# A change to a kernel

A Trainium2 kernel in Tile. Each change is traced through the code before it is run; then its result is given, and at the end why.

## The inputs

From the reference program:

~~~python
kernel_name = 'mk_recurrent_d2_jaxref_r8_8e7c6c'
~~~

The reference program's inputs, by name, type and shape:

~~~text
L0_attn_x: float32 [1, 2048, 128]
L0_attn_Wq: float32 [128, 128]
L0_attn_bq: float32 [128]
L0_attn_Wk: float32 [128, 128]
L0_attn_bk: float32 [128]
L0_attn_Wv: float32 [128, 128]
L0_attn_bv: float32 [128]
L0_ffn_Wqkv: float32 [384, 128]
L0_ffn_bqkv: float32 [384]
L0_ffn_Wo: float32 [128, 128]
L0_ffn_bo: float32 [128]
L0_ffn_g1: float32 [128]
L0_ffn_be1: float32 [128]
L0_ffn_g2: float32 [128]
L0_ffn_be2: float32 [128]
L0_ffn_Wg: float32 [8, 128]
L0_ffn_W1: float32 [8, 128, 512]
L0_ffn_b1: float32 [8, 512]
L0_ffn_W2: float32 [8, 512, 128]
L0_ffn_b2: float32 [8, 128]
L1_attn_W_qkv: float32 [128, 384]
L1_attn_W_out: float32 [128, 128]
L1_ffn_g1: float32 [128]
L1_ffn_g2: float32 [128]
L1_ffn_Wq: float32 [128, 128]
L1_ffn_Wkc: float32 [32, 128]
L1_ffn_Wvc: float32 [32, 128]
L1_ffn_Wo: float32 [128, 128]
L1_ffn_Wr: float32 [8, 128]
L1_ffn_expert_bias: float32 [8]
L1_ffn_sW1: float32 [128, 128]
L1_ffn_sW2: float32 [128, 128]
L1_ffn_sW3: float32 [128, 128]
L1_ffn_eW1: float32 [8, 128, 128]
L1_ffn_eW2: float32 [8, 128, 128]
L1_ffn_eW3: float32 [8, 128, 128]
~~~

## The kernel

This version passes the check below. Parts that the changes do not touch are left out, as marked.

~~~python
import math
from contextlib import ExitStack
import numpy as np
import concourse.bass as bass
import concourse.tile as tile
from concourse import mybir
from concourse.masks import make_identity
from concourse._compat import with_exitstack
F32 = mybir.dt.float32
F32R = mybir.dt.float32r
I32 = mybir.dt.int32
U8 = mybir.dt.uint8
AF = mybir.ActivationFunctionType
ALU = mybir.AluOpType
AX = mybir.AxisListType
PSUM = bass.MemoryType.PSUM
P = 128
T = 2048
NT = T // P
G = 4
NG = NT // G
GW = G * P
E = 8
FC = 4
H0 = 4
DK = P // H0
H1 = 16
HD = P // H1
CS = 64
NC = T // CS
GC = GW // CS
KR = 3 * DK + 2
FILL = "c13 s0 c1 s1 c1 z0 c1 z1 c1 z2 c1 S0 f0 f1 f2 c2 f0 f1 f2 c2 f0 f0 f1 c1 f2 f1 f2 c2 p4 f0 c1 p4 f1 c1 p4 f2 c1 p3 c1 p3 c1 p3 c1 p3 c1 p3 c1 p3 c1 c100 z3 S3 f3 p4 f3 p4 f3 p4 f3 p4 f3 k2 p4 c1000"
NS = NT + E - 1
SLOTS = NS * P
WROW = 2 * FC * P + FC + P
WAHEAD = 3
NEG = -1.0e38
PACKS = {
    "gate0": [("wv", P), ("woT", P), ("wgT", E), ("bv", 1), ("g1", 1), ("be1", 1)],
    "attn0": [("wqT", P), ("wkT", P), ("wvT", P), ("bq", 1), ("bk", 1)],
    "layer1": [
        ("wqkv", 3 * P), ("wout", P), ("wqT", P), ("wkcT", 3 * DK), ("wvcT", DK), ("woT", P),
        ("wrT", E), ("eb", E), ("g1", 1), ("g2", 1),
    ],
}
ROWS = [("bo", P), ("g1", P), ("be1", P), ("g2", P), ("be2", P), ("bv", P)]
@with_exitstack
def two_layers(ctx: ExitStack, tc: tile.TileContext, a: dict, out: bass.AP):
    nc = tc.nc
    consts = ctx.enter_context(tc.tile_pool(name="consts", bufs=1))
    weights = ctx.enter_context(tc.tile_pool(name="weights", bufs=1))
    keep = ctx.enter_context(tc.tile_pool(name="keep", bufs=1))
    small = ctx.enter_context(tc.tile_pool(name="small", bufs=4))
    dram = ctx.enter_context(tc.tile_pool(name="dram", bufs=1, space=bass.MemoryType.DRAM))
    ps_av = ctx.enter_context(tc.tile_pool(name="ps_av", bufs=1, space=PSUM))
    ps_ck = ctx.enter_context(tc.tile_pool(name="ps_ck", bufs=6, space=PSUM))
    xs = keep.tile([P, NT, P], F32, tag="xs", name="xs")
    x_in = a["x"].rearrange("(n p) d -> p n d", p=P)
    def load_x(g):
        sl = slice(g * G, (g + 1) * G)
        nc.sync.dma_start(xs[:, sl, :], x_in[:, sl, :])
    c0s, l0s = ExitStack(), ExitStack()
    c0 = c0s.enter_context(tc.tile_pool(name="c0", bufs=1))
    l0 = l0s.enter_context(tc.tile_pool(name="l0", bufs=1, side="right"))
    def pack(name, eng, pool):
        parts = PACKS[name]
        t = pool.tile([P, sum(w for _, w in parts)], F32, tag=name, name=name)
        eng.dma_start(t, a[name])
        lo = 0
        out = {}
        for part, w in parts:
            out[part] = t[:, lo : lo + w]
            lo += w
        return out
    load_x(0)
    wg0 = pack("gate0", nc.scalar, l0)
    load_x(1)
    rows_t = c0.tile([P, sum(w for _, w in ROWS)], F32, tag="rows", name="rows")
    nc.scalar.dma_start(rows_t, a["rows"].partition_broadcast(P))
    rows, lo = {}, 0
    for name, w in ROWS:
        rows[name] = rows_t[:, lo : lo + w]
        lo += w
    load_x(2)
    wa0 = pack("attn0", nc.scalar, l0)
    load_x(3)
    ident = consts.tile([P, P], F32, tag="ident", name="ident")
    make_identity(nc, ident)
    causal = consts.tile([P, P], F32, tag="causal", name="causal")
    nc.gpsimd.memset(causal, 0.0)
    nc.gpsimd.affine_select(
        out=causal, in_=causal, compare_op=ALU.is_ge, fill=NEG, base=0,
        pattern=[[-1, P]], channel_multiplier=1,
    )
    before_t = consts.tile([P, P], F32, tag="before_t", name="before_t")
    nc.gpsimd.memset(before_t, 1.0)
    nc.gpsimd.affine_select(
        out=before_t, in_=before_t, compare_op=ALU.is_gt, fill=0.0, base=0,
        pattern=[[1, P]], channel_multiplier=-1,
    )
    ones_t = consts.tile([P, P], F32, tag="ones_t", name="ones_t")
    nc.vector.memset(ones_t, 1.0)
    rev = consts.tile([P, E], F32, tag="rev", name="rev")
    for e in range(E):
        nc.gpsimd.memset(rev[:, e : e + 1], float(E - e))
    part_i = consts.tile([P, 1], I32, tag="part_i", name="part_i")
    part_f = consts.tile([P, 1], F32, tag="part_f", name="part_f")
    nc.gpsimd.iota(part_i, pattern=[[0, 1]], base=0, channel_multiplier=1)
    nc.vector.tensor_copy(part_f, part_i)
    first_i = consts.tile([P, NS], I32, tag="first_i", name="first_i")
    first_f = consts.tile([P, NS], F32, tag="first_f", name="first_f")
    nc.gpsimd.iota(first_i, pattern=[[P, NS]], base=0, channel_multiplier=0)
    nc.vector.tensor_copy(first_f, first_i)
    def evac(i, dst, src):
        if i % 2 == 0:
            nc.vector.tensor_copy(dst, src)
        else:
            nc.scalar.copy(dst, src)
    def at_once(gen):
        while True:
            try:
                next(gen)
            except StopIteration as end:
                return end.value
    def turns(gen, n):
        for _ in range(n):
            if next(gen, "end") == "end":
                break
    clock, later = [0], []
    def after(n, piece):
        later.append((clock[0] + n, piece))
    def tick():
        clock[0] += 1
        due = [x for x in later if x[0] <= clock[0]]
        later[:] = [x for x in later if x[0] > clock[0]]
        for _, piece in due:
            piece()
    def moments(src, tiles, name):
        mv = small.tile([P, len(tiles), 2], F32, tag="mv", name=f"mv_{name}", bufs=6)
        for i, n in enumerate(tiles):
            st = small.tile([P, 6], F32, tag="st", name=f"st_{name}_{n}")
            nc.vector.bn_stats(st, src[:, n, :P])
            nc.vector.bn_aggr(mv[:, i, :], st)
        return mv
    def rsqrt(ve, name):
        shape = [P, ve.shape[1]]
        vh = small.tile(shape, F32, tag="rs_vh", name=f"vh_{name}")
        t = small.tile(shape, F32, tag="rs_t", name=f"t_{name}")
        r = small.tile(shape, F32, tag="rs_r", name=f"r_{name}", bufs=6)
        nc.vector.tensor_scalar(
            r.bitcast(I32), ve.bitcast(I32), -0.5, float(0x5F3759DF), ALU.mult, ALU.add
        )
        nc.vector.tensor_scalar(vh, ve, -0.5, None, ALU.mult)
        for _ in range(3):
            nc.vector.tensor_tensor(t, r, r, ALU.mult)
            yield
            nc.vector.tensor_tensor(t, t, vh, ALU.mult)
            yield
            nc.vector.scalar_tensor_tensor(r, t, 1.5, r, ALU.add, ALU.mult)
            yield
        return r
    def factors(src, tiles, eps, name):
        mv = moments(src, tiles, name)
        ve = small.tile([P, len(tiles)], F32, tag="rs_ve", name=f"ve_{name}")
        nc.vector.tensor_scalar(ve, mv[:, :, 1], eps, None, ALU.add)
        r = at_once(rsqrt(ve, name))
        mr = small.tile([P, len(tiles)], F32, tag="mr", name=f"mr_{name}", bufs=6)
        nc.vector.scalar_tensor_tensor(mr, mv[:, :, 0], -1.0, r, ALU.mult, ALU.mult)
        return r, mr
    def scale_shift(dst, src, r, mr):
        nc.gpsimd.tensor_scalar(dst, src, r, mr, ALU.mult, ALU.add)
    def bank(name, pool=None, tag="ck"):
        return (pool or ps_ck).tile([P, GW], F32, tag=tag, name=name)
    def scale_shift_by(i, dst, src, r, mr):
        if i % 2 == 0:
            scale_shift(dst, src, r, mr)
        else:
            nc.scalar.activation(dst, src, AF.Identity, bias=mr, scale=r)
    def by_tile(ps):
        return ps.rearrange("p (j d) -> p j d", j=G)
    def transposed(src, g, name):
        tp = bank(f"tp_{name}_{g}")
        for j in range(G):
            nc.tensor.transpose(tp[:, j * P : (j + 1) * P], src[:, g * G + j, :P], ident)
        return tp
    def spread(row, shape=(P, G, P)):
        return row.unsqueeze(1).to_broadcast(list(shape))
    def first_of_largest(v, pool, name, nt=NT):
        mx = pool.tile([P, nt], F32, tag=f"fl_mx{nt}", name=f"flm_{name}", bufs=2)
        oh = pool.tile([P, nt, E], F32, tag=f"fl_oh{nt}", name=f"flo_{name}", bufs=2)
        cm = pool.tile([P, nt], F32, tag=f"fl_cm{nt}", name=f"flc_{name}", bufs=2)
        whole = [P, nt, E]
        nc.vector.tensor_reduce(mx, v, AX.X, ALU.max)
        yield
        nc.vector.tensor_tensor(oh, v, mx.unsqueeze(2).to_broadcast(whole), ALU.is_equal)
        yield
        nc.vector.tensor_tensor(oh, oh, rev.unsqueeze(1).to_broadcast(whole), ALU.mult)
        yield
        nc.vector.tensor_reduce(cm, oh, AX.X, ALU.max)
        yield
        nc.vector.tensor_tensor(oh, oh, cm.unsqueeze(2).to_broadcast(whole), ALU.is_equal)
        yield
        return mx, oh
    def gate_stream(z, s, g, th):
        sl = slice(g * G, (g + 1) * G)
        nc.scalar.activation(th, z[:, sl, :], AF.Tanh, scale=0.5)
        nc.vector.scalar_tensor_tensor(th, th, 1.0, z[:, sl, :], ALU.add, ALU.mult)
        nc.vector.scalar_tensor_tensor(th, th, 0.5, s[:, sl, :], ALU.mult, ALU.mult)
        nc.gpsimd.tensor_tensor(xs[:, sl, :], xs[:, sl, :], th, ALU.add)
    wf = l0.tile([P, P], F32, tag="wf", name="wf")
    bf = l0.tile([P, P], F32, tag="bf", name="bf")
    ps = bank("wf_ps")
    nc.tensor.matmul(ps[:, :P], lhsT=wg0["wv"], rhs=wg0["woT"], start=True, stop=True)
    nc.vector.tensor_tensor(wf, ps[:, :P], ident, ALU.add)
    ps = bank("bf_ps")
    nc.tensor.matmul(
        ps[:, :P], lhsT=wg0["bv"].to_broadcast([P, P]), rhs=wg0["woT"], start=True, stop=True
    )
    nc.vector.tensor_tensor(bf, ps[:, :P], rows["bo"], ALU.add)
    bq_s = l0.tile([P, 1], F32, tag="bq_s", name="bq_s")
    nc.vector.tensor_scalar(bq_s, wa0["bq"], 1.0 / math.sqrt(P), None, ALU.mult)
    xn = l0.tile([P, NT, P], F32, tag="xn", name="xn0")
    xnT = l0.tile([P, T], F32, tag="xnT", name="xnT0")
    y = c0.tile([P, NT, P + 1], F32, tag="y", name="y0")
    yT = l0.tile([P, T], F32, tag="yT", name="yT0")
    lg = l0.tile([P, NT, E], F32, tag="lg", name="lg0")
    qT = c0.tile([P, T], F32, tag="qT", name="qT0")
    kT = c0.tile([P, T], F32, tag="kT", name="kT0")
    val = c0.tile([P, NT, P + 1], F32, tag="val", name="val0")
    s0 = c0.tile([P, NT, P], F32, tag="s0", name="s0")
    nc.gpsimd.memset(val[:, :, P : P + 1], 1.0)
    nc.gpsimd.iota(
        y[:, :, P : P + 1].bitcast(I32), pattern=[[P, NT]], base=0, channel_multiplier=1
    )
    def f_x(lo, hi):
        tiles = list(range(lo, hi))
        r, mr = factors(xs, tiles, 1e-5, f"x0_{lo}")
        for i, n in enumerate(tiles):
            scale_shift_by(n, xn[:, n, :], xs[:, n, :], r[:, i : i + 1], mr[:, i : i + 1])
# ... lines 241 to 255 left out
    def f_yT(g):
        cols = slice(g * GW, (g + 1) * GW)
        nc.scalar.activation(
            yT[:, cols], transposed(y, g, "y0"), AF.Identity, bias=wg0["be1"], scale=wg0["g1"]
        )
    def f_lg(g):
        ps = bank(f"lg0_{g}")
        for j in range(G):
            n = g * G + j
            nc.tensor.matmul(
                ps[:, j * E : (j + 1) * E], lhsT=yT[:, n * P : (n + 1) * P], rhs=wg0["wgT"],
                start=True, stop=True,
            )
        nc.vector.tensor_copy(
            lg[:, g * G : (g + 1) * G, :], ps[:, : G * E].rearrange("p (j e) -> p j e", j=G)
        )
# ... lines 272 to 293 left out
    sorted_in = dram.tile([SLOTS, P + 1], F32, tag="sorted_in", name="sorted_in")
    moe_d = dram.tile([T + SLOTS, P], F32, tag="moe_d", name="moe_d")
    slots = sorted_in.rearrange("(n p) d -> p n d", p=P)
    for lo, hi in ((0, 12), (12, NS)):
        blank = c0.tile([P, 12, P + 1], F32, tag="probs", name=f"blank{lo}", bufs=2)
# ... lines 299 to 312 left out
    cum = l0.tile([P, E * NT + 1], F32, tag="cum", name="cum")
# ... lines 314 to 319 left out
    room = small.tile([P, E], F32, tag="room", name="room")
# ... lines 321 to 324 left out
    ends = small.tile([P, E], F32, tag="ends", name="ends")
    nc.vector.tensor_tensor_scan(ends, ones_t[:, :E], room, 0.0, ALU.mult, ALU.add)
    shift = small.tile([P, E], F32, tag="shift", name="shift")
# ... lines 328 to 330 left out
    place = l0.tile(whole, F32, tag="place", name="place")
# ... lines 332 to 337 left out
    slot = l0.tile([P, NT], I32, tag="slot", name="slot")
    slot_f = small.tile([P, NT], F32, tag="slot_f", name="slot_f")
    nc.vector.tensor_reduce(slot_f, place, AX.X, ALU.add)
    nc.vector.tensor_copy(slot, slot_f)
    def apart(ins, group):
        tc.declare_no_dep(ins.ins, group=group, reason="each writes rows of its own")
        tc.add_to_no_dep_group(group, ins.ins)
# ... lines 345 to 353 left out
    owner = l0.tile([P, NS, E], F32, tag="owner", name="owner")
# ... lines 355 to 358 left out
    owned = small.tile([P, NS], F32, tag="owned", name="owned")
    nc.vector.tensor_reduce(owned, owner, AX.X, ALU.add)
    nc.vector.tensor_scalar(owned, owned, float(E - 1), float(P), ALU.min, ALU.mult)
    wrow = l0.tile([P, NS], I32, tag="wrow", name="wrow")
# ... lines 363 to 365 left out
    def causal_scores(n):
# ... lines 367 to 369 left out
        mx = small.tile([P, NG], F32, tag="mx", name=f"mx{n}")
        pr = c0.tile([P, T], F32, tag="probs", name=f"probs{n}", bufs=2)
# ... lines 372 to 383 left out
        if len(parts) > 1:
            neg = small.tile([P, 1], F32, tag="neg", name=f"neg{n}")
# ... lines 386 to 389 left out
    def causal_close(n, pr):
# ... lines 391 to 393 left out
        def turn(i):
            tp = bank(f"pt{n}_{i}")
            for j, k in enumerate(blocks[i]):
                nc.tensor.transpose(
                    tp[:, j * P : (j + 1) * P], pr[:, k * P : (k + 1) * P], ident
                )
            pt = c0.tile([P, GW], F32, tag="pt", name=f"pts{n}_{i}", bufs=3)
            w = len(blocks[i]) * P
            evac(1 if n >= NT - 5 else i + 1, pt[:, :w], tp[:, :w])
            return pt
# ... lines 404 to 414 left out
        rec = small.tile([P, 1], F32, tag="rec", name=f"rec{n}")
        nc.vector.reciprocal(rec, po[:, P : P + 1])
        nc.vector.scalar_tensor_tensor(
            s0[:, n, :], po[:, :P], rec, rows["bv"], ALU.mult, ALU.add
        )
    def causal_rows():
        before = None
        for n in range(NT):
            pr = causal_scores(n)
            yield
            if before is not None:
                yield from causal_close(*before)
                closed.append(before[0])
            before = (n, pr)
        yield from causal_close(*before)
        closed.append(before[0])
    closed = []
    wts, xts, ids, hts = {}, {}, {}, {}
    def expert_weights(t):
        w = l0.tile([P, WROW], F32, tag="wt", name=f"wt{t}", bufs=WAHEAD + 1)
        nc.gpsimd.indirect_dma_start(
            out=w, out_offset=None, in_=a["f0_experts"],
            in_offset=bass.IndirectOffsetOnAxis(ap=wrow[:, t : t + 1], axis=0),
        )
        wts[t] = w
    def expert_rows(t):
        k = min(G, NS - t)
        xr = l0.tile([P, G, P + 1], F32, tag="xr", name=f"xr{t}", bufs=3)
        nc.sync.dma_start(
            xr[:, :k, :],
            sorted_in[t * P : (t + k) * P, :].rearrange("(n p) d -> p n d", p=P),
        )
        return xr, k
    def expert_turn(t, xr, k):
        tp = bank(f"xt{t}")
        for j in range(k):
            nc.tensor.transpose(tp[:, j * P : (j + 1) * P], xr[:, j, :P], ident)
        xt = l0.tile([P, GW], F32, tag="xt", name=f"xts{t}", bufs=2)
        nc.vector.tensor_scalar(
            xt[:, : k * P], tp[:, : k * P], wg0["g1"], wg0["be1"], ALU.mult, ALU.add
        )
        for j in range(k):
            xts[t + j] = xt[:, j * P : (j + 1) * P]
            ids[t + j] = xr[:, j, P : P + 1].bitcast(I32)
    def expert_first(t):
        w = wts[t]
        ps = bank(f"eh{t}")
        ht = l0.tile([P, FC, P], F32, tag="ht", name=f"ht{t}", bufs=2)
# ... lines 463 to 476 left out
    def expert_second(t):
# ... lines 478 to 484 left out
        o = l0.tile([P, P], F32, tag="eo", name=f"eos{t}", bufs=4)
# ... lines 486 to 492 left out
        )
    ca = causal_rows()
    for t in range(WAHEAD):
        expert_weights(t)
    rowsx = expert_rows(0)
    turns(ca, 12)
    for t in range(NS + 1):
        if t < NS:
# ... lines 501 to 509 left out
        if t % 2 == 0:
            turns(ca, 1)
    l0s.close()
    moe = c0.tile([P, NT, P], F32, tag="moe", name="moe")
# ... lines 514 to 523 left out
    def z_stats(i):
        for g in (2 * i, 2 * i + 1):
            sl = slice(g * G, (g + 1) * G)
            nc.gpsimd.tensor_tensor(moe[:, sl, :], moe[:, sl, :], y[:, sl, :P], ALU.add)
        tiles = list(range(i * NT // 2, (i + 1) * NT // 2))
        r, mr = factors(moe, tiles, 1e-5, f"z0_{i}")
        for k, n in enumerate(tiles):
            zr[n] = (r[:, k : k + 1], mr[:, k : k + 1])
    def z_group(g):
        sl = slice(g * G, (g + 1) * G)
        for n in range(g * G, (g + 1) * G):
            scale_shift_by(n, moe[:, n, :], moe[:, n, :], *zr.pop(n))
        nc.vector.tensor_tensor(moe[:, sl, :], moe[:, sl, :], spread(rows["g2"]), ALU.mult)
        nc.gpsimd.tensor_tensor(moe[:, sl, :], moe[:, sl, :], spread(rows["be2"]), ALU.add)
        th = c0.tile([P, G, P], F32, tag="th", name=f"th0_{g}", bufs=2)
        gate_stream(moe, s0, g, th)
    wl1 = pack("layer1", nc.sync, weights)
    wqkv1, wout1 = wl1["wqkv"], wl1["wout"]
    f1_wqT, f1_wkc, f1_wvcT, f1_woT = wl1["wqT"], wl1["wkcT"], wl1["wvcT"], wl1["woT"]
    f1_g1, f1_g2, f1_wrT = wl1["g1"], wl1["g2"], wl1["wrT"]
    xn = keep.tile([P, NT, P], F32, tag="xn1", name="xn1")
    s1 = keep.tile([P, NT, P], F32, tag="s1", name="s1")
    comb_d = dram.tile([NG, E, GW], F32, tag="comb_d", name="comb_d")
    parts_d = dram.tile([NG, 2, P, GW], F32, tag="parts_d", name="parts_d")
    r1 = ctx.enter_context(tc.tile_pool(name="r1", bufs=1, side="right", reuse_waits="tile"))
    a1s = ExitStack()
    a1 = a1s.enter_context(tc.tile_pool(name="a1", bufs=1, side="right", reuse_waits="tile"))
    def row(name, dtype=F32):
        return r1.tile([P, GW], dtype, tag="row", name=name, bufs=9)
    def flip(dst, src, name, scale=None, i=0):
        tp = bank(f"tp_{name}")
        for j in range(G):
            nc.tensor.transpose(tp[:, j * P : (j + 1) * P], src[:, j, :], ident)
        if scale is not None:
            nc.vector.tensor_scalar(dst, tp, scale, None, ALU.mult)
        else:
            evac(i, dst, tp)
    def onto_tokens(ps, lhs, w, width):
        for j in range(G):
            nc.tensor.matmul(
                ps[:, j * width : (j + 1) * width], lhsT=lhs[:, j * P : (j + 1) * P], rhs=w,
                start=True, stop=True,
            )
        return ps[:, : G * width].rearrange("p (j w) -> p j w", j=G)
    xnT, nx2T, nxT = {}, {}, {}
    qs = {0: r1.tile([KR, H0, GW], F32R, tag="qs0", name="qs0")}
    ks = r1.tile([KR, T], F32R, tag="ks", name="ks")
    nc.gpsimd.memset(ks[3 * DK :, :].bitcast(F32), 1.0)
    val2 = r1.tile([P, NT, DK], F32, tag="val", name="val2")
    ones = ones_t[:, :DK]
    def load_queries(g):
        for i, j in enumerate((0, 0, 1)):
            nc.sync.dma_start(
                qs[g][i * DK : (i + 1) * DK, :, :].bitcast(F32),
                parts_d[g, j].rearrange("(h k) t -> k h t", h=H0),
            )
    xr1, keyed = {}, set()
    def front_stats(gs):
        n = len(gs) * G
        mv = moments(xs, list(range(gs[0] * G, (gs[-1] + 1) * G)), f"x1_{gs[0]}")
        ve = small.tile([P, 2 * n], F32, tag="rs_ve", name=f"ve_x1_{gs[0]}")
        nc.vector.tensor_scalar(ve[:, :n], mv[:, :, 1], 1e-5, None, ALU.add)
        nc.vector.tensor_scalar(ve[:, n:], mv[:, :, 1], 1.0 + 1e-6, 1e-11, ALU.mult, ALU.add)
        r = at_once(rsqrt(ve, f"x1_{gs[0]}")).rearrange("p (i j) -> p i j", i=2)
        mr = small.tile([P, 2, n], F32, tag="mr8", name=f"mr_x1_{gs[0]}", bufs=2)
        nc.vector.scalar_tensor_tensor(
            mr, mv[:, :, 0].unsqueeze(1).to_broadcast([P, 2, n]), -1.0, r, ALU.mult, ALU.mult
        )
        for k in range(n):
            xr1[gs[0] * G + k] = [
                (r[:, i, k : k + 1], mr[:, i, k : k + 1]) for i in range(2)
            ]
    def front(g):
        cols = slice(g * GW, (g + 1) * GW)
        tiles = slice(g * G, (g + 1) * G)
        nx = row(f"nx_{g}").rearrange("p (j d) -> p j d", j=G)
        for j in range(G):
            scale_shift_by(j, nx[:, j, :], xs[:, g * G + j, :], *xr1[g * G + j][1])
        yield
        nxT = row(f"nxT_{g}")
        flip(nxT, nx, f"nx_{g}", scale=f1_g1)
        yield
        ps = bank(f"k2_{g}")
        nc.tensor.matmul(ps[: 3 * DK, :], lhsT=f1_wkc, rhs=nxT, start=True, stop=True)
        nc.scalar.copy(ks[: 3 * DK, cols], ps[: 3 * DK, :])
        low = slice(DK, 2 * DK)
        nc.vector.tensor_tensor(ks[low, cols], ps[low, :], ks[low, cols].bitcast(F32), ALU.subtract)
        keyed.add(g)
        yield
        ps = bank(f"q2_{g}")
        nc.tensor.matmul(ps, lhsT=f1_wqT, rhs=nxT, start=True, stop=True)
        scale = 1.0 / math.sqrt(DK)
        qh, ql = row(f"qh_{g}", F32R), row(f"ql_{g}", F32R)
        nc.scalar.mul(qh, ps, scale)
        nc.vector.scalar_tensor_tensor(ql, ps, scale, qh.bitcast(F32), ALU.mult, ALU.subtract)
        for i, t in enumerate((qh, ql)):
            nc.sync.dma_start(parts_d[g, i], t.bitcast(F32))
        if g == 0:
            load_queries(0)
        yield
        nc.scalar.copy(val2[:, tiles, :], onto_tokens(bank(f"v2_{g}"), nxT, f1_wvcT, DK))
        for n in range(g * G, (g + 1) * G):
            scale_shift_by(n, xn[:, n, :], xs[:, n, :], *xr1[n][0])
        xnT[g] = keep.tile([P, GW], F32, tag="xT", name=f"xnT1_{g}", bufs=2 * NG)
        flip(xnT[g], xn[:, tiles, :], f"xn1_{g}", i=1)
        yield
    hmask = a1.tile([P, H1], F32, tag="hmask", name="hmask")
    half = a1.tile([P, H1 // 2], F32, tag="half", name="half")
    same = a1.tile([P, P], F32, tag="same", name="same")
# ... lines 633 to 648 left out
    late_f = a1.tile([P, CS], F32, tag="late_f", name="late_f")
    late = a1.tile([P, CS], U8, tag="late", name="late")
# ... lines 651 to 658 left out
    masked = a1.tile([P, 1], F32, tag="masked", name="masked")
    nc.gpsimd.memset(masked, -65000.0)
    def strip(m, i):
        q = m[i * CS : (i + 1) * CS, :, 16:48]
        return q.rearrange("p m (q i d) -> p m q i d", q=2, i=2)[:, :, :, i, :]
    def columns(m, at, pair):
        return m[:, at, 0:32] if pair % 2 == 1 else m[:, at, 32:64]
    vbs = []
    for b in range(2):
        vb = a1.tile([P, GC * H1 // 4, 64], F32, tag=f"vb{b}", name=f"vb{b}")
        nc.gpsimd.memset(vb, 0.0)
        vbs.append(vb)
    ob = a1.tile([P, 1, 64], F32, tag="ob", name="ob")
# ... lines 672 to 674 left out
    wv = a1.tile([P, P], F32, tag="wv", name="wv")
# ... lines 676 to 680 left out
    cumk = a1.tile([P, NC + 1], F32, tag="cumk", name="cumk")
    cumv = a1.tile([P, NC + 1], F32, tag="cumv", name="cumv")
# ... lines 683 to 685 left out
    def chunk_group(g):
        c0 = g * GC
        while g not in xnT:
            yield
        qT, kT = row(f"qT1_{g}"), row(f"kT1_{g}")
# ... lines 691 to 698 left out
        xsum = small.tile([P, GC], F32, tag="xsum", name=f"xsum{g}", bufs=2)
# ... lines 700 to 708 left out
        m = small.tile([P, 2, GC], F32, tag="cm", name=f"cm{g}", bufs=2)
# ... lines 710 to 727 left out
        past = a1.tile([P, GW], F32, tag="past", name=f"past{g}", bufs=2)
# ... lines 729 to 755 left out
    def chunk_keys(n, have):
        kxs = []
        for i in range(2):
            c = (2 * n + i) % GC
            kx = a1.tile(whole, F32, tag="kx", name=f"kx{n}_{i}", bufs=3)
            nc.gpsimd.tensor_tensor(
                kx, have[1][:, c * CS : (c + 1) * CS].unsqueeze(1).to_broadcast(whole),
                half.unsqueeze(2).to_broadcast(whole), ALU.mult,
            )
            kxs.append(kx)
        return kxs
    def chunk_scores(n, b, have, kxs):
        s = ps_ck.tile(whole, F32, tag="ck", name=f"ls{n}_{b}")
        of = slice(b * P // 2, (b + 1) * P // 2)
        for i in range(2):
            c = (2 * n + i) % GC
            nc.tensor.matmul(
                s[i * CS : (i + 1) * CS], lhsT=have[0][of, c * CS : (c + 1) * CS],
                rhs=kxs[i][of], start=True, stop=True,
            )
        return s
    def chunk_maxima(n, b, s):
        nc.vector.copy_predicated(
            s, late.unsqueeze(1).to_broadcast(whole), masked.unsqueeze(2).to_broadcast(whole)
        )
        mx = small.tile([P, H1 // 2], F32, tag="lmx", name=f"lmx{n}_{b}")
        nc.vector.tensor_reduce(mx, s, AX.X, ALU.max, negate=True)
        return mx
    def chunk_turn(n, b, pr):
        tp = ps_ck.tile([P, G, P], F32, tag="ck", name=f"ltp{n}_{b}")
        for j in range(G):
            nc.tensor.transpose(tp[:, j, :], pr[:, 2 * j : 2 * j + 2, :], ident)
        yield
        pt = a1.tile([P, G, P], F32, tag="lpt", name=f"lpt{n}_{b}", bufs=3)
        nc.scalar.copy(pt, tp)
        yield
        return pt
    def chunk_close(n, pts, have):
# ... lines 794 to 814 left out
        rec = small.tile([P, P], F32, tag="lrec", name=f"lrec{n}", bufs=1)
# ... lines 816 to 819 left out
    def chunk_out(g, o):
        tiles = slice(g * G, (g + 1) * G)
        ps = onto_tokens(bank(f"s1_{g}"), o, wout1, P)
        yield
        nc.scalar.copy(s1[:, tiles, :], ps)
        yield
    def chunked():
        before = None
        for g in range(NG):
            have = yield from chunk_group(g)
            kxs = chunk_keys(g * G, have)
            for n in range(g * G, (g + 1) * G):
                now, prs, pts = kxs, [], []
                if n % G + 1 < G:
                    kxs = chunk_keys(n + 1, have)
                for b in range(2):
                    s = chunk_scores(n, b, have, now)
                    if before is not None:
                        t = chunk_turn(before[0], b, before[1][b])
                        next(t)
                    yield
                    mx = chunk_maxima(n, b, s)
                    if before is not None:
                        pts.append((yield from t))
                    else:
                        yield
                    pr = a1.tile(whole, F32, tag="lp", name=f"lp{n}_{b}", bufs=3)
                    for h in range(H1 // 2):
                        nc.scalar.activation(
                            pr[:, h, :], s[:, h, :], AF.Exp, bias=mx[:, h : h + 1]
                        )
                        if h % 4 == 3:
                            yield
                    prs.append(pr)
                if before is not None:
                    yield from chunk_close(before[0], pts, before[2])
                    if before[0] % G == G - 1:
                        yield from chunk_out(before[0] // G, before[2][3])
                before = (n, prs, have)
        pts = []
        for b in range(2):
            pts.append((yield from chunk_turn(before[0], b, before[1][b])))
        yield from chunk_close(before[0], pts, before[2])
        yield from chunk_out(NG - 1, before[2][3])
    def peaks(b):
        mx = small.tile([P, H0, G, NG], F32, tag="mx2", name=f"mx2_{b}", bufs=2)
        for i, h in [(i, h) for i in range(NG) for h in range(H0)]:
            while i not in keyed:
                yield
            for j in range(G):
                q = qs[b][: 3 * DK, h, j * P : (j + 1) * P]
                s = bank(f"pk{b}_{h}_{j}_{i}")
                nc.tensor.matmul(
                    s, lhsT=q, rhs=ks[: 3 * DK, i * GW : (i + 1) * GW], start=True, stop=True
                )
                after(1, lambda h=h, j=j, i=i, s=s: nc.vector.tensor_reduce(
                    mx[:, h, j, i : i + 1], s, AX.X, ALU.max
                ))
                yield
        yield
        yield
        neg = small.tile([P, H0, G], F32, tag="neg2", name=f"neg2_{b}", bufs=2)
        nhl = small.tile([P, 2, H0 * G], F32R, tag="nhl", name=f"nhl_{b}", bufs=2)
        nc.vector.tensor_reduce(neg, mx, AX.X, ALU.max, negate=True)
        neg = neg.rearrange("p h j -> p (h j)")
        nc.vector.tensor_copy(nhl[:, 0, :], neg)
        nc.vector.tensor_tensor(nhl[:, 1, :], neg, nhl[:, 0, :].bitcast(F32), ALU.subtract)
        yield
        tp = bank(f"tp_n{b}")
        rows = 2 * H0 * G
        nc.tensor.transpose(
            tp[:rows, :P], nhl.rearrange("p i r -> p (i r)").bitcast(F32), ident
        )
        yield
        nt = small.tile([rows, P], F32R, tag="nt", name=f"nt_{b}", bufs=2)
        nc.vector.tensor_copy(nt, tp[:rows, :P])
        nc.sync.dma_start(
            qs[b][3 * DK :, :, :].rearrange("i h (j q) -> i (h j) q", q=P).bitcast(F32),
            nt.bitcast(F32),
        )
    steps = [(b, k) for b in range(NG) for k in range(NT)]
    exs, boths, accs, sums, raw, oTs = {}, {}, {}, {}, {}, {}
    def scores_of(i, h):
        b, k = steps[i]
        if h % 2 == 0:
            exs[i, h // 2] = f1.tile([P, 2, GW], F32, tag="ex", name=f"ex{b}_{k}_{h}", bufs=9)
        s = bank(f"st{b}_{k}_{h}")
        nc.tensor.matmul(
            s, lhsT=ks[:, k * P : (k + 1) * P], rhs=qs[b][:, h, :], start=True, stop=True
        )
        ex = exs[i, h // 2][:, h % 2, :]
        after(1, lambda: nc.scalar.activation(ex, s, AF.Exp))
    def values_of(i):
        b, k = steps[i]
        if k == 0:
            accs[b] = bank(f"av2{b}", ps_av, "av2")
        for h in range(H0):
            nc.tensor.matmul(
                accs[b][h * DK : (h + 1) * DK, :], lhsT=val2[:, k, :], rhs=exs[i, h // 2][:, h % 2, :],
                start=k == 0, stop=k == NT - 1,
            )
        if k == NT - 1:
            raw[b], acc = row(f"oT2_{b}"), accs.pop(b)
            after(2, lambda: nc.vector.tensor_copy(raw[b], acc))
        if k % 2 == 1:
            boths[i] = []
            for h in range(2):
                both = f1.tile([P, 2, GW], F32, tag="both", name=f"both{b}_{k}_{h}", bufs=3)
                nc.gpsimd.tensor_tensor(both, exs.pop((i - 1, h)), exs.pop((i, h)), ALU.add)
                boths[i].append(both)
    def totals_of(i):
        b, k = steps[i]
        both = boths.pop(i)
        if k == 1:
            sums[b] = bank(f"to2{b}", ps_av, "to2")
        for h in range(H0):
            nc.tensor.matmul(
                sums[b][h * DK : (h + 1) * DK, :], lhsT=ones, rhs=both[h // 2][:, h % 2, :],
                start=k == 1, stop=k == NT - 1,
            )
        if k == NT - 1:
            rec, total, o = row(f"rec2_{b}"), sums.pop(b), raw.pop(b)
            for j in range(G):
                of = slice(j * P, (j + 1) * P)
                after(2 + j, lambda of=of: nc.vector.reciprocal(rec[:, of], total[:, of]))
            after(2 + G, lambda: nc.vector.tensor_tensor(o, o, rec, ALU.mult))
            after(3 + G, lambda: oTs.update({b: o}))
    def first_two(g, lg):
        each = [P, G, E]
        m0 = small.tile([P, G], F32, tag="m0", name=f"m0_{g}")
        nc.vector.tensor_reduce(m0, lg, AX.X, ALU.max)
        yield
        nc.vector.tensor_tensor(lg, lg, m0.unsqueeze(2).to_broadcast(each), ALU.subtract)
        yield
        nc.scalar.activation(lg, lg, AF.Exp)
        yield
        nc.vector.tensor_reduce(m0, lg, AX.X, ALU.add)
        yield
        nc.vector.reciprocal(m0, m0)
        yield
        nc.vector.tensor_tensor(lg, lg, m0.unsqueeze(2).to_broadcast(each), ALU.mult)
        yield
        p1, oh1 = yield from first_of_largest(lg, small, f"r1_{g}", G)
        nc.vector.scalar_tensor_tensor(lg, oh1, -4.0, lg, ALU.mult, ALU.add)
        yield
        p2, oh2 = yield from first_of_largest(lg, small, f"r2_{g}", G)
        e2 = small.tile([P, G], F32, tag="e2", name=f"e2_{g}")
        c1 = small.tile([P, G], F32, tag="c1", name=f"c1_{g}")
        nc.vector.tensor_tensor(e2, p2, p1, ALU.subtract)
        yield
        nc.scalar.activation(e2, e2, AF.Exp)
        yield
        nc.vector.tensor_scalar(c1, e2, 1.0, None, ALU.add)
        yield
        nc.vector.reciprocal(c1, c1)
        yield
        nc.vector.tensor_tensor(e2, e2, c1, ALU.mult)
        nc.vector.tensor_tensor(oh1, oh1, c1.unsqueeze(2).to_broadcast(each), ALU.mult)
        yield
        nc.vector.tensor_tensor(oh2, oh2, e2.unsqueeze(2).to_broadcast(each), ALU.mult)
        yield
        nc.vector.tensor_tensor(oh1, oh1, oh2, ALU.add)
        yield
        return oh1
    def route(g):
        sl = slice(g * G, (g + 1) * G)
        while g not in oTs:
            yield
        ps = onto_tokens(bank(f"ao2_{g}"), oTs.pop(g), f1_woT, P)
        yield
        nc.vector.tensor_tensor(xn[:, sl, :], ps, xn[:, sl, :], ALU.add)
        yield
        mv = moments(xn, list(range(g * G, (g + 1) * G)), f"r2_{g}")
        yield
        ms = small.tile([P, G], F32, tag="ms", name=f"ms_r2_{g}")
        nc.vector.tensor_tensor(ms, mv[:, :, 0], mv[:, :, 0], ALU.mult)
        nc.vector.tensor_tensor(ms, ms, mv[:, :, 1], ALU.add)
        nc.vector.tensor_scalar(ms, ms, 1e-6, None, ALU.add)
        r = yield from rsqrt(ms, f"r2_{g}")
        nx = row(f"nx2_{g}").rearrange("p (j d) -> p j d", j=G)
        for j in range(G):
            nc.vector.tensor_scalar(
                nx[:, j, :], xn[:, g * G + j, :], r[:, j : j + 1], None, ALU.mult
            )
        yield
        tp = bank(f"tp_nx2_{g}")
        for j in range(G):
            nc.tensor.transpose(tp[:, j * P : (j + 1) * P], nx[:, j, :], ident)
        yield
        hi, lo = [
            keep.tile([P, GW], F32R, tag="xT", name=f"nx2T_{g}_{i}", bufs=2 * NG) for i in range(2)
        ]
        nc.vector.tensor_scalar(hi, tp, f1_g2, None, ALU.mult)
        nc.vector.scalar_tensor_tensor(
            lo, tp, f1_g2, hi.bitcast(F32), ALU.mult, ALU.subtract
        )
        nx2T[g] = hi, lo
        yield
        ps = bank(f"lg1_{g}")
        for j in range(G):
            for part in (hi, lo):
                nc.tensor.matmul(
                    ps[:, j * E : (j + 1) * E], lhsT=part[:, j * P : (j + 1) * P].bitcast(F32),
                    rhs=f1_wrT, start=part is hi, stop=part is lo,
                )
        yield
        ps = ps[:, : G * E].rearrange("p (j e) -> p j e", j=G)
        lg = small.tile([P, G, E], F32, tag="lg1", name=f"lg1s_{g}")
        nc.vector.tensor_tensor(lg, ps, spread(wl1["eb"], (P, G, E)), ALU.add)
        yield
        comb = yield from first_two(g, lg)
        tp = bank(f"tp_c{g}")
        for j in range(G):
            nc.tensor.transpose(tp[:E, j * P : (j + 1) * P], comb[:, j, :], ident)
        yield
        ct = row(f"ct{g}")[:E, :]
        nc.vector.tensor_scalar(ct, tp[:E, :], 0.5, None, ALU.mult)
        nc.sync.dma_start(comb_d[g], ct)
        yield
    ck, pk = chunked(), peaks(0)
    fronts = {g: front(g) for g in range(NG)}
    acts = {
        "c": lambda n: turns(ca, n), "s": z_stats, "z": z_group, "k": lambda n: turns(ck, n),
        "S": lambda g: front_stats([0, 1, 2] if g == 0 else [g]),
        "f": lambda g: turns(fronts[g], 1),
        "p": lambda n: [(turns(pk, 1), tick()) for _ in range(n)],
    }
    for step in FILL.split():
        acts[step[0]](int(step[1:]))
    c0s.close()
    f1 = ctx.enter_context(tc.tile_pool(name="f1", bufs=1, reuse_waits="tile"))
    for g in range(1, NG):
        qs[g] = f1.tile([KR, H0, GW], F32R, tag=f"qs{g}", name=f"qs{g}")
        load_queries(g)
    mo = []
    def weights_in():
        t = ctx.enter_context(tc.tile_pool(name="mo", bufs=1, side="right", reuse_waits="tile"))
        mo.append(t)
        w2 = t.tile([P, E + 1, P], F32, tag="w2", name="w2")
        whl = [t.tile([P, E + 1, 2, P], F32R, tag=f"w{i}", name=f"w{i}") for i in range(2)]
        nc.sync.dma_start(w2, a["f1_experts"][:, :, 2, :])
        mo.extend([*whl, w2])
        for lo in range(0, E + 1, 3):
            es = slice(lo, lo + 3)
            w = t.tile([P, 3, 2, P], F32, tag="w", name=f"w_{lo}", bufs=1)
            nc.sync.dma_start(w, a["f1_experts"][:, es, 0:2, :])
            for e in range(3):
                nc.vector.tensor_copy(whl[0][:, lo + e], w[:, e])
                nc.gpsimd.tensor_tensor(
                    whl[1][:, lo + e], w[:, e], whl[0][:, lo + e].bitcast(F32), ALU.subtract
                )
            yield
    def product(name, e, i, x):
        ps = bank(name)
        for k, (part, of) in enumerate(((0, 0), (1, 0), (0, 1))):
            nc.tensor.matmul(
                ps, lhsT=mo[1 + part][:, e, i, :], rhs=x[of], start=k == 0, stop=k == 2
            )
        return ps
    def experts(g):
        acc = bank(f"eo1_{g}")
        def close(e, h):
            nc.tensor.matmul(acc, lhsT=mo[3][:, e, :], rhs=h, start=e == 0, stop=e == E)
        before = []
        for e in range(E + 1):
            if e > 0:
                c = mo[0].tile([P, GW], F32, tag="cb", name=f"cb{g}_{e}", bufs=3)
                nc.sync.dma_start(c, comb_d[g, e - 1].partition_broadcast(P))
            gate = product(f"g{g}_{e}", e, 0, nx2T[g])
            h = mo[0].tile([P, GW], F32, tag="h1", name=f"h1_{g}_{e}", bufs=4)
            after(1, lambda h=h, gate=gate: nc.scalar.activation(h, gate, AF.Tanh, scale=0.5))
            after(2, lambda h=h, gate=gate: nc.vector.scalar_tensor_tensor(
                h, h, 1.0, gate, ALU.add, ALU.mult
            ))
            yield
            up = product(f"u{g}_{e}", e, 1, nx2T[g])
            if e == 0:
                after(2, lambda h=h, up=up: nc.vector.scalar_tensor_tensor(
                    h, h, 0.5, up, ALU.mult, ALU.mult
                ))
            else:
                after(2, lambda h=h, up=up: nc.vector.tensor_tensor(h, h, up, ALU.mult))
                after(3, lambda h=h, c=c: nc.gpsimd.tensor_tensor(h, h, c, ALU.mult))
            before.append((e, h))
            yield
            if len(before) > 2:
                close(*before.pop(0))
                yield
        for b in before:
            for _ in range(3):
                yield
            close(*b)
        yield
        sl = slice(g * G, (g + 1) * G)
        m = mo[0].tile([P, GW], F32, tag="h1", name=f"moe1_{g}", bufs=4)
        nc.scalar.copy(m, acc)
        yield
        tp = ps_ck.tile([P, G, P], F32, tag="ck", name=f"tp_moe{g}")
        for j in range(G):
            nc.tensor.transpose(tp[:, j, :], m[:, j * P : (j + 1) * P], ident)
        yield
        nc.vector.tensor_tensor(xn[:, sl, :], tp, xn[:, sl, :], ALU.add)
        yield
        th = mo[0].tile([P, G, P], F32, tag="h1", name=f"th_{g}", bufs=4)
        gate_stream(xn, s1, g, th)
        nc.sync.dma_start(out.rearrange("(n p) d -> p n d", p=P)[:, sl, :], xs[:, sl, :])
        yield
    def some_experts():
        yield from weights_in()
        for g in range(NG - 1):
            yield from experts(g)
    ga = iter(())
    for i, _ in enumerate(pk):
        tick()
        if i % 2 == 0:
            turns(ck, 1)
    tas = [route(g) for g in range(NG)]
    for i in range(len(steps) + 4):
        for h in range(H0):
            tick()
            if i < len(steps):
                b, k = steps[i]
                if k == 0 and h == 0 and b + 1 < NG:
                    pk = peaks(b + 1)
                if k == 4 and h == 0 and b + 1 == NG:
                    turns(ck, 1000)
                    a1s.close()
                    ga = some_experts()
                scores_of(i, h)
                turns(pk, 1 + (h == 3))
                turns(ck, 1 + h % 2)
                turns(ga, 1)
            if h == 2 and 0 <= i - 1 < len(steps):
                values_of(i - 1)
            if h == 1 and 0 <= i - 3 < len(steps) and steps[i - 3][1] % 2 == 1:
                totals_of(i - 3)
            if tas:
                turns(tas[0], 1)
            while tas and tas[0].gi_frame is None:
                tas.pop(0)
    while tas:
        tick()
        turns(tas[0], 1)
        turns(ga, 1)
        while tas and tas[0].gi_frame is None:
            tas.pop(0)
    for _ in ga:
        tick()
    for _ in experts(NG - 1):
        tick()
    while later:
        tick()
def _layout(d):
    col = lambda b: b.reshape(P, 1)
    f0 = {k[7:]: v for k, v in d.items() if k.startswith("L0_ffn_")}
    f1 = {k[7:]: v for k, v in d.items() if k.startswith("L1_ffn_")}
    a0 = {k[8:]: v for k, v in d.items() if k.startswith("L0_attn_")}
    parts = {
        "gate0": {
            "wv": f0["Wqkv"][2 * P : 3 * P], "woT": f0["Wo"].T, "wgT": f0["Wg"].T,
            "bv": col(f0["bqkv"][2 * P : 3 * P]), "g1": col(f0["g1"]), "be1": col(f0["be1"]),
        },
        "attn0": {
            "wqT": a0["Wq"].T, "wkT": a0["Wk"].T, "wvT": a0["Wv"].T,
            "bq": col(a0["bq"]), "bk": col(a0["bk"]),
        },
        "layer1": {
            "wqkv": d["L1_attn_W_qkv"], "wout": d["L1_attn_W_out"], "wqT": f1["Wq"].T,
            "wkcT": np.concatenate([f1["Wkc"].T] * 3, axis=1), "wvcT": f1["Wvc"].T,
            "woT": f1["Wo"].T, "wrT": f1["Wr"].T, "eb": np.broadcast_to(f1["expert_bias"], (P, E)),
            "g1": col(f1["g1"]), "g2": col(f1["g2"]),
        },
    }
    out = {
        name: np.concatenate([parts[name][part] for part, _ in widths], axis=1)
        for name, widths in PACKS.items()
    }
    rows = {
        "bo": f0["bo"], "g1": f0["g1"], "be1": f0["be1"], "g2": f0["g2"], "be2": f0["be2"],
        "bv": a0["bv"],
    }
    out["rows"] = np.concatenate([rows[name] for name, _ in ROWS])
    out["x"] = a0["x"].reshape(T, P)
    out["f0_experts"] = np.concatenate(
        [
            f0["W1"],
            f0["W2"].reshape(E, FC, P, P).transpose(0, 2, 1, 3).reshape(E, P, FC * P),
            f0["b1"].reshape(E, FC, P).transpose(0, 2, 1),
            np.broadcast_to(f0["b2"][:, None, :], (E, P, P)),
        ],
        axis=2,
    ).reshape(E * P, WROW)
    out["f1_experts"] = np.stack(
        [
            np.concatenate([f1[f"sW{i}"].T[:, None, :], f1[f"eW{i}"].transpose(2, 0, 1)], axis=1)
            for i in (1, 3, 2)
        ],
        axis=2,
    )
    return {name: np.ascontiguousarray(v) for name, v in out.items()}
def kernel(**inputs):
    import concourse.bacc as bacc
    from concourse.bass_utils import run_bass_kernel_spmd
    arrays = _layout({name: np.asarray(v) for name, v in inputs.items()})
    nc = bacc.Bacc("TRN2", target_bir_lowering=False, num_devices=1)
    aps = {
        name: nc.dram_tensor(
            f"in_{name}_dram", v.shape, mybir.dt.from_np(v.dtype), kind="ExternalInput"
        ).ap()
        for name, v in arrays.items()
    }
    out = nc.dram_tensor("out_0_dram", (T, P), F32, kind="ExternalOutput").ap()
    with tile.TileContext(nc, schedule_with_timeline_sim=True) as tc:
        two_layers(tc, aps, out)
    r = run_bass_kernel_spmd(
        nc, [{f"in_{name}_dram": v for name, v in arrays.items()}], core_ids=[0]
    )
    return r.results[0]["out_0_dram"].reshape(1, T, P)
~~~

## The check

Each version is built for the chip and then run in the instruction-level simulator with its race detector on. The run must end, and the outputs must be finite and agree with the reference within bounds. A version can fail by a data race, a semaphore race, a deadlock, NaN or inf, wrong values, a read of memory that it has not written, or a refusal by the build. The simulator fills memory that was never written with NaN and refuses most reads of bytes that still belong to an earlier tile. Tile gives a tile its slot at its first write; tiles of one tag take their slots in the order in which the code first writes them, while other ready work may be reordered; a deadlock over slots is found when the kernel is built.

## Change 1, to the kernel above

~~~diff
--- before.py
+++ after.py
@@ -30,7 +30,7 @@
 NC = T // CS
 GC = GW // CS
 KR = 3 * DK + 2
-FILL = "c13 s0 c1 s1 c1 z0 c1 z1 c1 z2 c1 S0 f0 f1 f2 c2 f0 f1 f2 c2 f0 f0 f1 c1 f2 f1 f2 c2 p4 f0 c1 p4 f1 c1 p4 f2 c1 p3 c1 p3 c1 p3 c1 p3 c1 p3 c1 p3 c1 c100 z3 S3 f3 p4 f3 p4 f3 p4 f3 p4 f3 k2 p4 c1000"
+FILL = "c13 s0 s1 z0 z1 C11 z2 S0 f0 f1 f2 c2 f0 c1 f0 f0 f1 f1 c1 f2 f2 f1 c1 f2 c1 p6 f0 c1 p6 f1 c1 p6 f2 c1 p6 c1 p6 c1 p6 c1 p6 c1 p6 c1 p6 c1 c100 z3 S3 f3 p4 f3 p4 f3 p4 f3 p4 f3 k2 p4 c1000"
 NS = NT + E - 1
 SLOTS = NS * P
 WROW = 2 * FC * P + FC + P
@@ -1038,7 +1038,11 @@
         yield
     ck, pk = chunked(), peaks(0)
     fronts = {g: front(g) for g in range(NG)}
+    def rows_until(n):
+        while n not in closed:
+            turns(ca, 1)
     acts = {
+        "C": rows_until,
         "c": lambda n: turns(ca, n), "s": z_stats, "z": z_group, "k": lambda n: turns(ck, n),
         "S": lambda g: front_stats([0, 1, 2] if g == 0 else [g]),
         "f": lambda g: turns(fronts[g], 1),
~~~

### Trace

1. Hunks.
 - Hunk 1 rewrites `FILL`. The head loses its `c1` steps between `s0` and `z2` and gains `C11`. The front stages 2 to 4 of groups 0 to 2 are reordered, and the `p4`/`p3` runs become `p6`. Touched in order only, among others: `s0`, `moe`, `xs`, tag `row` (9 slots), tag `ck` (6 banks), `ks`, `qs0`, `mx2`.
 - Hunk 2 adds `rows_until`, which turns `ca` until `n` is in `closed`, and its dispatch key `"C"`.

2. Does `C11` dispatch and end? `acts[step[0]](int(step[1:]))` gives `rows_until(11)`. `closed = []` is bound before the first turn, and `closed.append(before[0])` adds plain row numbers. Row 11 is appended in the trip n=12, while the generator still has work, so the loop cannot spin on an exhausted `ca`.

3. Is `s0` written before `z0` and `z1` read it? `z_group` calls `gate_stream(moe, s0, g, th)`, which reads four rows of `s0`. Before `FILL`, `ca` has had 12 turns, plus one for each even t in 0..23, which is 24. `c13` makes 37, and `z0` and `z1` now run there instead of at 39 and 40. The yields inside `causal_close` are partly left out, so a bound is needed. The old string reached `z2` at 24+13+4 = 41 turns, and `z2` reads row 11. Row 7 closes in the trip n=8. After it come the separate yields of n=9, 10, 11 and 12 before row 11 is written. Row 7 is therefore written no later than turn 37, and row 3 earlier. Both reads follow their writes.

4. `z2` reads rows 8 to 11. `closed` gets 11 only after `yield from causal_close(*before)` returns, so the writes to `s0` stand ahead of `z2`. Steps `s0` and `s1` need only `moe` and `y`, and fill `zr` before `z0`, `z1` and `z2` pop it. `z3` still follows `c100`.

5. Do the fronts keep five turns each? Group 0: one, one, two, then one after the first `p6`. Group 1: one, two, one, one. Group 2: one, two, one, one. All are 5. `front_stats` for 0 to 2 still comes after `z2`, so it reads the finished `xs`.

6. Can tag `row` block? First writes are now nx0, nx1, nx2, nxT0, qh0, ql0, nxT1, nxT2, qh1: nine. Then `ql1`, `qh2` and `ql2` need three slots again, and those of `nx0`, `nx1` and `nx2` will do. Each `nx` is last read by its `flip`, already issued at that point. Group 3's four rows next need four more, and those of `nxT0`, `qh0`, `ql0` and `nxT1` will do. The last reads are stage 5 of groups 0 and 1 and the `parts_d` stores, all earlier in the code. No circular wait arises.

7. Do the peaks start too soon? At the first `p6`, group 0 has run stage 4, which calls `load_queries(0)`, and groups 0 to 2 have passed `keyed.add(g)`. There are 3+6 = 9 runs of 6, so 54 turns, of which 48 issue the 3 times 16 products for i=0..2. The next trip is i=3. After the first two `f3` the loop `while i not in keyed: yield` spends eight empty turns. The third `f3` adds 3, after which 12 products run, 60 of 64. The rest run in the later `enumerate(pk)` loop. No product reads unwritten `ks`.

8. Do six peak banks in a row exhaust `ck`? The `p` action calls `tick()` after every turn, and `after(1, ...)` is due at that tick, so each bank's `tensor_reduce` is issued before the next product. `turn(i)` in `causal_close` allocates, transposes and evacuates `tp` without a yield. The front stages also hold no bank over a yield. PSUM engine conflicts within one bank are ordered by Tile's dependencies.

9. The later phase shifts: about ten fewer trips in the `enumerate(pk)` loop, hence some five fewer turns of `ck` there. In the main loop the live banks are about one score, two peaks, one chunk `s`, one chunk `tp` and one of `route`: six by this rough count. The banks of `chunk_close` and `chunk_group` are partly left out and are not guessed at. Tag `xT` (8 slots) needs groups 0 and 1 finished before `nx2T_2`, near i=50. With six `ck` turns per step, a shift of five is small. `turns(ck, 1000)` still drains before `a1s.close()`.

10. Engine and operand rules: no instruction is added, only order moves, so every operand keeps its shape and memory. The mean of `mx2` is not altered: each column is still written once before `neg` reads it.

11. Weighing: no fault is found. The riskiest new access is the read of rows 4 to 7 of `s0` by `z1` at turn 37, closed by the one `yield` per row after `causal_scores(n)`; `z2` is closed by `while n not in closed:`. What remains is a slot wait from the shifted chunk phase. The forecast is a pass.

Verdict before the run: it passes the check (chance of passing: 90 in 100).

### Result

The version passed the check.

## Why change 1 passed

A near version read memory that it had not written, or went out of bounds:

~~~text
RuntimeError: Attempt to read data for sbuf tensor s0_142 (id: 30) accessed memory that's partially uninitialized
~~~

From that version to this one:

~~~diff
--- before.py
+++ after.py
@@ -31,5 +31,5 @@
 GC = GW // CS
 KR = 3 * DK + 2
-FILL = "c13 s0 s1 z0 z1 z2 S0 c2 f0 f1 f2 c2 f0 c1 f0 f0 f1 f1 c1 f2 f2 f1 c1 f2 c1 p6 f0 c1 p6 f1 c1 p6 f2 c1 p6 c1 p6 c1 p6 c1 p6 c1 p6 c1 p6 c1 c100 z3 S3 f3 p4 f3 p4 f3 p4 f3 p4 f3 k2 p4 c1000"
+FILL = "c13 s0 s1 z0 z1 C11 z2 S0 f0 f1 f2 c2 f0 c1 f0 f0 f1 f1 c1 f2 f2 f1 c1 f2 c1 p6 f0 c1 p6 f1 c1 p6 f2 c1 p6 c1 p6 c1 p6 c1 p6 c1 p6 c1 p6 c1 c100 z3 S3 f3 p4 f3 p4 f3 p4 f3 p4 f3 k2 p4 c1000"
 NS = NT + E - 1
 SLOTS = NS * P
@@ -1039,5 +1039,9 @@
     ck, pk = chunked(), peaks(0)
     fronts = {g: front(g) for g in range(NG)}
+    def rows_until(n):
+        while n not in closed:
+            turns(ca, 1)
     acts = {
+        "C": rows_until,
         "c": lambda n: turns(ca, n), "s": z_stats, "z": z_group, "k": lambda n: turns(ck, n),
         "S": lambda g: front_stats([0, 1, 2] if g == 0 else [g]),
~~~

The change moves the `s0` reads of `z0` and `z1` earlier; `z2` now waits for row 11, and `z3` still follows `c100`. `ca` has had 24 turns before `FILL`, and `c13` makes 37. `z0`, `z1` and `z2` used to run at turns 39, 40 and 41.

The weakest place is `z2`. Through `gate_stream(moe, s0, g, th)` it reads rows 8 to 11 of `s0`. The line `while n not in closed:` with `C11` turns `ca` until row 11 is closed. `closed.append(before[0])` comes only after `causal_close`, so the write of `s0[:, 11, :]` stands earlier in the code.

The near version lacks `C11` and runs `z2` at turn 37. Its message names `s0_142` as partially uninitialized. `z0` and `z1` stand at the same turn in both versions, and this version passes. The failing read is therefore that of `z2`. In the earlier passing kernel, four `c1` steps protected it.

`z1` has a bound of its own. Row 11 was written by turn 41 there, and the yields after `causal_scores` of rows 9 to 12 put row 7 at turn 37 or earlier.

The rule comes from the code and the message: Tile orders a read behind a write only if the code issues that write first. Otherwise, where nothing wrote those bytes before, the simulator meets unwritten bytes.

On a chip. No chip run of this version is shown, and a pass in the simulator leaves that open.

The trace in hindsight. The forecast was right. Steps 3 and 4 decided it: 24 and 13 make 37 turns, row 7 is bounded by the four yields, and `C11` covers row 11. The counts of 48 and 60 peak products, the nine `row` slots and the ten fewer trips (50 products before, 60 now) all recount.

Step 10 is false in "The mean of `mx2`": those columns hold maxima, taken with `ALU.max`.

Step 9 used a rough count of six live banks and rested on left-out lines of `chunk_close` and `chunk_group`. The pass settles that doubt about slot waits for this build. Step 11 ranked `z1` above `z2` as the riskiest read; the near run shows the failure at `z2`, whose closing line step 11 also named.

To carry over. When a schedule string moves a consumer ahead of generator turns, count the turns up to each read and find which row the producer has written by then. A loop on a completion list closes the read only if the list is appended after the write.
